# A change to a kernel

A Trainium2 kernel in Tile for eight cores. Each change is traced through the code before it is run; then its result is given, and at the end why.

## The inputs

From the reference program:

~~~python
kernel_name = 'mk_conv_preact_d1_conv_nchw256_8b64b0'
def setup_float32(seed: int = 0):
    np.random.seed(seed)
    _w = jnp.asarray
    def _rec_inputs():
        import jax
        import jax.numpy as jnp
        _gk = jax.random.key(0)
        x = 7.22e-05 + 1 * jax.random.normal(jax.random.fold_in(_gk, 1), (32, 256, 32, 32), jnp.float32)
        return x
    x = _rec_inputs()
    def _L0_conv_setup():
        import jax, jax.numpy as jnp
        import numpy as np
        N_HEADS = 8
        EMBED_C = 256
        OUT_C = 256
        MASK_CENTER = True
        def _to_multihead(t):
            B, C, S = t.shape
            return jnp.transpose(t.reshape(B, N_HEADS, C // N_HEADS, S), (0, 1, 3, 2))
        key = jax.random.key(0)
        ks = jax.random.split(key, 5)
        B, C, H, W = (32, 256, 32, 32)
        x = jax.random.normal(ks[0], (B, C, H, W), dtype=jnp.float32)
        s = 1.0 / np.sqrt(C)
        q_w = jax.random.normal(ks[1], (EMBED_C, C), dtype=jnp.float32) * s
        q_b = jax.random.normal(ks[2], (EMBED_C,), dtype=jnp.float32) * s
        kv_w = jax.random.normal(ks[3], (EMBED_C + OUT_C, C), dtype=jnp.float32) * s
        kv_b = jax.random.normal(ks[4], (EMBED_C + OUT_C,), dtype=jnp.float32) * s
        return {'x': x, 'q_w': q_w, 'q_b': q_b, 'kv_w': kv_w, 'kv_b': kv_b}
    _L0_conv_all = _L0_conv_setup()
    _L0_conv_in = {k: v for k, v in _L0_conv_all.items() if k in ('q_w', 'q_b', 'kv_w', 'kv_b', )}
    del _L0_conv_all
    return {
        "x": x,
        "L0_conv_q_w": _L0_conv_in["q_w"],
        "L0_conv_q_b": _L0_conv_in["q_b"],
        "L0_conv_kv_w": _L0_conv_in["kv_w"],
        "L0_conv_kv_b": _L0_conv_in["kv_b"],
    }
def setup_inputs():
    return {k: jnp.asarray(v).astype(jnp.bfloat16) for k, v in setup_float32(0).items()}
~~~

## The kernel

This version passes the check below.

~~~python
import concourse.bass as bass
import concourse.tile as tile
from concourse import mybir
BF = mybir.dt.bfloat16
F32 = mybir.dt.float32
ALU = mybir.AluOpType
ACTF = mybir.ActivationFunctionType
def input_shard_spec():
    return {"x": (("core_a", "core_b", "hbm"), None, None, None)}
def kernel(tc, ins, outs):
    nc = tc.nc
    x = ins["x"]
    out = outs[0]
    NI = x.shape[0]
    S = 1024
    CH = 256
    NC = S // CH
    xv = x[:, :, :, :].rearrange("b (t p) h w -> b p t (h w)", p=128)
    ov = out[:, :, :, :].rearrange("(r b) (t p) h w -> b t p r (h w)", b=NI, p=128)
    scale = 1.0 / float(32.0) ** 0.5
    from contextlib import ExitStack
    with ExitStack() as es:
        cpool = es.enter_context(tc.sbuf_pool(name="const", bufs=1))
        rpool = es.enter_context(tc.sbuf_pool(name="recv", bufs=1))
        xpool = es.enter_context(tc.sbuf_pool(name="x", bufs=1))
        qkv = es.enter_context(tc.sbuf_pool(name="qkv", bufs=2))
        ppool = es.enter_context(tc.sbuf_pool(name="p", bufs=7))
        wk = es.enter_context(tc.sbuf_pool(name="wk", bufs=2))
        sps = es.enter_context(tc.psum_pool(name="sps", bufs=3))
        ops = es.enter_context(tc.psum_pool(name="ops", bufs=2))
        recv = [[rpool.tile([128, 8, S], BF, name=f"rv{b}_{t}") for t in range(2)] for b in range(NI)]
        cc = es.enter_context(
            tc.collective(
                replica_groups=[list(range(8))],
                shared_outs=[recv[b][t][:] for b in range(NI) for t in range(2)],
                sems=2 * NI - 1 + NC,
            )
        )
        xt = []
        for b in range(NI):
            xt.append(xpool.tile([128, 2, S], BF, name=f"x{b}"))
        nc.sync.dma_start(out=xt[0][:, 0, :], in_=xv[0][:, 0, :])
        nc.scalar.dma_start(out=xt[0][:, 1, :], in_=xv[0][:, 1, :])
        wq = ppool.tile([128, 2, 256], BF, name="wq", tag="pt")
        nc.sync.dma_start(out=wq[:], in_=ins["L0_conv_q_w"][:, :].rearrange("(t p) c -> p t c", p=128))
        wkv = ppool.tile([128, 4, 256], BF, name="wkv", tag="pt")
        nc.sync.dma_start(out=wkv[:], in_=ins["L0_conv_kv_w"][:, :].rearrange("(t p) c -> p t c", p=128))
        bqk = cpool.tile([128, 4], BF, name="bqk")
        nc.sync.dma_start(out=bqk[:, 0:2], in_=ins["L0_conv_q_b"][:].rearrange("(t p) -> p t", p=128))
        nc.sync.dma_start(out=bqk[:, 2:4], in_=ins["L0_conv_kv_b"][0:256].rearrange("(t p) -> p t", p=128))
        bv1 = cpool.tile([1, 256], BF, name="bv1")
        nc.sync.dma_start(out=bv1[:], in_=ins["L0_conv_kv_b"][256:512].rearrange("(o c) -> o c", o=1))
        for b in range(1, NI):
            nc.sync.dma_start(out=xt[b][:], in_=xv[b])
        ones = cpool.tile([128, 128], BF, name="ones")
        nc.vector.memset(ones[:], 1.0)
        ident = cpool.tile([128, 128], BF, name="ident")
        nc.gpsimd.affine_select(out=ident[:], in_=ones[:, :128], pattern=[[-1, 128]], compare_op=ALU.is_equal,
                                fill=0.0, base=0, channel_multiplier=1)
        gtmp = cpool.tile([128, 128], F32, name="gtmp")
        nc.vector.memset(gtmp[:], 0.125)
        gmat = cpool.tile([128, 128], F32, name="gmat")
        nc.gpsimd.affine_select(out=gmat[:], in_=gtmp[:], pattern=[[-8, 16], [0, 8]], compare_op=ALU.is_ge,
                                fill=0.0, base=0, channel_multiplier=1)
        nc.gpsimd.affine_select(out=gmat[:], in_=gmat[:], pattern=[[8, 16], [0, 8]], compare_op=ALU.is_ge,
                                fill=0.0, base=7, channel_multiplier=-1)
        dsel = cpool.tile([128, NC, 32], BF, name="dsel")
        nc.vector.memset(dsel[:], 0.0)
        for c in range(NC):
            nc.vector.memset(dsel[:, c, c : c + 1], 1.0)
        rsel = cpool.tile([128, NC, 4, 32], BF, name="rsel")
        for c in range(NC):
            nc.gpsimd.affine_select(out=rsel[:, c], in_=ones[:, :128].rearrange("p (a b) -> p a b", a=4),
                                    pattern=[[-32, 4], [0, 32]], compare_op=ALU.is_equal,
                                    fill=0.0, base=-c, channel_multiplier=1)
        dinit = cpool.tile([128, CH], F32, name="dinit")
        nc.vector.memset(dinit[:], 1.0)
        for c in range(NC):
            lo = 1 if c == 0 else 0
            nc.gpsimd.affine_select(out=dinit[:, lo:],
                                    in_=dinit[:, lo:], pattern=[[0, CH - lo]], compare_op=ALU.not_equal,
                                    fill=0.0, base=-c, channel_multiplier=1)
            for h in range(1, 4):
                nc.gpsimd.affine_select(out=dinit[:, lo:], in_=dinit[:, lo:], pattern=[[0, CH - lo]],
                                        compare_op=ALU.not_equal, fill=0.0, base=-(c + 32 * h), channel_multiplier=1)
        neghalf = cpool.tile([128, 2], F32, name="neghalf")
        nc.vector.memset(neghalf[:], -0.5)
        wT = cpool.tile([128, 2, 768], BF, name="wT")
        for ct in range(2):
            tp = sps.tile([128, 768], BF, name="tp", tag="S")
            for o in range(6):
                src = wq[:, o, ct * 128 : ct * 128 + 128] if o < 2 else wkv[:, o - 2, ct * 128 : ct * 128 + 128]
                nc.tensor.transpose(tp[:, o * 128 : o * 128 + 128], src, ident[:])
            nc.vector.tensor_copy(wT[:, ct, :], tp[:])
        bvb = cpool.tile([128, 2, 256], BF, name="bvb")
        bp = sps.tile([128, 256], F32, name="bp", tag="S")
        nc.tensor.matmul(bp[:], lhsT=ones[0:1, 0:128], rhs=bv1[:], start=True, stop=True)
        for j in range(2):
            nc.vector.tensor_copy(bvb[:, j, :], bp[:])
        dones = cpool.tile([128, 32], BF, name="dones")
        nc.vector.memset(dones[:], 1.0)
        st_img = {}
        def norm_parts(b):
            D = {"done": set()}
            st_img[b] = D
            def alloc():
                D["stats"] = wk.tile([128, 2, 2, 6], F32, name="stats")
                D["mv"] = wk.tile([128, 2, 2], F32, name="mv")
                D["q"] = [qkv.tile([128, S], BF, name=f"q{t}") for t in range(2)]
                D["k"] = [qkv.tile([128, S], BF, name=f"k{t}") for t in range(2)]
                D["v"] = qkv.tile([128, 8, 256], BF, name="v")
            def st(t, k):
                def f():
                    if t == 0 and k == 0:
                        alloc()
                    nc.vector.bn_stats(D["stats"][:, t, k, :], xt[b][:, t, k * 512 : k * 512 + 512])
                    if k == 1:
                        nc.vector.bn_aggr(D["mv"][:, t, :], D["stats"][:, t, :, :])
                return f
            def chain_a():
                mv = D["mv"]
                sq = wk.tile([128, 2], F32, name="sq")
                nc.vector.tensor_tensor(sq[:], mv[:, :, 0], mv[:, :, 0], ALU.mult)
                nc.vector.scalar_tensor_tensor(mv[:, :, 1], mv[:, :, 1], 1e-5, sq[:], ALU.add, ALU.add)
            def chain_b():
                mv = D["mv"]
                gp = aux()
                nc.tensor.matmul(gp[:, 0:4], lhsT=gmat[:], rhs=mv[:].rearrange("p a b -> p (a b)"), start=True, stop=True)
                gs = wk.tile([128, 2, 2], F32, name="gs")
                D["gs"] = gs
                nc.vector.tensor_copy(gs[:].rearrange("p a b -> p (a b)"), gp[:, 0:4])
                sq2 = wk.tile([128, 2], F32, name="sq2")
                nc.vector.tensor_tensor(sq2[:], gs[:, :, 0], gs[:, :, 0], ALU.mult)
                var = wk.tile([128, 2], F32, name="var")
                nc.vector.tensor_tensor(var[:], gs[:, :, 1], sq2[:], ALU.subtract)
                nc.vector.tensor_scalar(var[:], var[:], 1e-5, None, ALU.max)
                rstd = wk.tile([128, 2], F32, name="rstd")
                D["rstd"] = rstd
                nc.gpsimd.tensor_tensor(rstd[:], var[:], neghalf[:], ALU.pow)
            def xn(n):
                def f():
                    if n == 0:
                        D["nmr"] = wk.tile([128, 2], F32, name="nmr")
                        nc.vector.scalar_tensor_tensor(D["nmr"][:], D["gs"][:, :, 0], -1.0, D["rstd"][:], ALU.mult, ALU.mult)
                        D["xn"] = qkv.tile([128, 2, S], BF, name="xn", bufs=1)
                    sl = slice(n * 512, n * 512 + 512)
                    for t in range(2):
                        nc.vector.tensor_scalar(D["xn"][:, t, sl], xt[b][:, t, sl], D["rstd"][:, t : t + 1],
                                                D["nmr"][:, t : t + 1], ALU.mult, ALU.add)
                return f
            return [st(0, 0), st(0, 1), st(1, 0), st(1, 1), chain_a, chain_b, xn(0), xn(1)]
        def aux():
            return ops.tile([128, 512], F32, name="aux", tag="od")
        def qk(b, which, t, n, eng="v"):
            def f():
                D = st_img[b]
                D["done"].add(("qk"[which], t, n))
                dst = D["q" if which == 0 else "k"][t]
                pp = aux()
                o = which * 256 + t * 128
                sl = slice(n * 512, n * 512 + 512)
                for ct in range(2):
                    nc.tensor.matmul(pp[:], lhsT=wT[:, ct, o : o + 128], rhs=D["xn"][:, ct, sl],
                                     start=(ct == 0), stop=(ct == 1))
                bias = bqk[:, which * 2 + t : which * 2 + t + 1]
                if eng == "v":
                    nc.vector.tensor_scalar(dst[:, sl], pp[:], bias, None, ALU.add)
                else:
                    nc.scalar.activation(dst[:, sl], pp[:], ACTF.Identity, bias=bias)
            return f
        def vv(b, m):
            def f():
                D = st_img[b]
                D["done"].add(("v", m))
                pp = aux()
                for n in range(2):
                    kb = 2 * m + n
                    for ct in range(2):
                        nc.tensor.matmul(pp[:, n * 256 : n * 256 + 256], lhsT=D["xn"][:, ct, kb * 128 : kb * 128 + 128],
                                         rhs=wT[:, ct, 512:768], start=(ct == 0), stop=(ct == 1))
                nc.vector.tensor_tensor(D["v"][:, 2 * m : 2 * m + 2, :], pp[:].rearrange("p (a b) -> p a b", a=2),
                                        bvb[:], ALU.add)
            return f
        def emit_S(b, t, c, j):
            D = st_img[b]
            assert {("k", t, (2 * j + 1) // 4), ("q", t, c // 2)} <= D["done"], (b, t, c, j, D["done"])
            Q, K = D["q"][t], D["k"][t]
            diag = j == c
            w = 384 if diag else 512
            pts = []
            for g in range(2):
                sp = sps.tile([128, 2, 512], F32, name="sp", tag="S")
                for i in range(2):
                    for u in range(2):
                        h = 2 * g + u
                        kb = 2 * j + i
                        r = slice(32 * h, 32 * h + 32)
                        lo, off = (256, 128) if diag and i == 1 else (i * 256, 0)
                        nc.tensor.matmul(sp[:, u, lo : lo + CH - off], lhsT=K[r, kb * 128 : kb * 128 + 128],
                                         rhs=Q[r, c * CH + off : c * CH + CH], start=True, stop=True)
                pt = ppool.tile([128, 2, 512], BF, name="pt")
                nc.scalar.activation(pt[:, :, :w], sp[:, :, :w], ACTF.Exp, scale=scale)
                if diag:
                    v = pt[:].rearrange("p u (i f) -> p u i f", i=2)[:, :, :, :128]
                    nc.gpsimd.affine_select(out=v, in_=v, pattern=[[0, 2], [0, 2], [1, 128]], compare_op=ALU.is_ge,
                                            fill=0.0, base=-1, channel_multiplier=-1)
                pts.append(pt)
            return pts
        cur = {}
        vq, pq, oq = [], [], []
        def emit_PV(slot, pts, now):
            b, t, c, j, first, last, direct = slot
            D = st_img[b]
            assert ("v", j) in D["done"], (b, t, c, j)
            V = D["v"]
            if first:
                cur["od"] = ops.tile([128, 2, CH], F32, name="od", tag="od")
            od = cur["od"]
            diag = j == c
            for kind in range(2):
                for i in range(2):
                    for h in range(4):
                        r = slice(32 * h, 32 * h + 32)
                        if kind == 0:
                            lhsT = V[:, 2 * j + i, 128 * t + 32 * h : 128 * t + 32 * h + 32]
                        else:
                            lhsT = dones[:] if direct else dsel[:, c, :]
                        lo, off = (256, 128) if diag and i == 1 else (i * 256, 0)
                        nc.tensor.matmul(od[r, kind, off:], lhsT=lhsT, rhs=pts[h // 2][:, h % 2, lo : lo + CH - off],
                                         start=(first and kind == 0 and i == 0), stop=(last and kind == 1 and i == 1),
                                         skip_group_check=True, tile_position=(0, 32 * h))
            if not last:
                return
            if direct:
                sl = slice(c * CH, c * CH + CH)
                rd = wk.tile([128, CH], F32, name="rd", tag="rec")
                if c == 0:
                    nc.vector.tensor_scalar(od[:, 1, 0:1], od[:, 1, 0:1], 1.0, None, ALU.add)
                nc.vector.reciprocal(rd[:], od[:, 1, :])
                at = wk.tile([128, CH], BF, name="atd", tag="recb")
                nc.vector.tensor_tensor(at[:], od[:, 0, :], rd[:], ALU.mult)
                ot = wk.tile([128, CH], BF, name="otd", tag="dsb")
                nc.vector.tensor_tensor(ot[:], at[:], xt[b][:, t, sl], ALU.add)
                sem = cc.sems[2 * b + t + c]
                dst = recv[b][t][:, :, sl]
                inc = cc.remote_dma_broadcast_einops(dst, ot[:], remote_sem=sem, repeat="R p f -> S p R f")
                cc.wait_inc(sem, inc, acquire=[dst])
                nc.sync.dma_start(out=ov[b, t][:, :, sl], in_=dst)
                return
            if c == 0:
                D["o", t] = wk.tile([128, NC, CH], BF, name="osb")
                D["d", t] = wk.tile([128, CH], F32, name="dsb")
            osb, dsb = D["o", t], D["d", t]
            nc.vector.tensor_copy(osb[:, c, :], od[:, 0, :])
            nc.vector.tensor_tensor(dsb[:], od[:, 1, :], dinit[:] if c == 0 else dsb[:], ALU.add)
            if c == NC - 1:
                G = {}
                def rcp(n):
                    def f():
                        if n == 0:
                            G["rec"] = wk.tile([128, CH], F32, name="rec")
                            G["recb"] = wk.tile([128, CH], BF, name="recb")
                        sl = slice(n * 128, n * 128 + 128)
                        nc.vector.reciprocal(G["rec"][:, sl], dsb[:, sl])
                        nc.vector.tensor_copy(G["recb"][:, sl], G["rec"][:, sl])
                    return f
                def rpb(n):
                    def f():
                        rp = aux()
                        for i in range(2):
                            nc.tensor.matmul(rp[:, i * 256 : i * 256 + 256],
                                             lhsT=rsel[:, 2 * n + i].rearrange("p a b -> p (a b)"),
                                             rhs=G["recb"][:], start=True, stop=True)
                        o2 = osb[:, 2 * n : 2 * n + 2, :].rearrange("p c f -> p (c f)")
                        nc.vector.tensor_tensor(o2, o2, rp[:], ALU.mult)
                        sl = slice(n * 512, n * 512 + 512)
                        nc.gpsimd.tensor_tensor(o2, o2, xt[b][:, t, sl], ALU.add)
                    return f
                def send():
                    sem = cc.sems[2 * b + t]
                    inc = cc.remote_dma_broadcast_einops(recv[b][t][:], osb[:].rearrange("p c f -> p (c f)"), remote_sem=sem,
                                                         repeat="R p f -> S p R f")
                    cc.wait_inc(sem, inc, acquire=[recv[b][t][:]])
                    nc.sync.dma_start(out=ov[b, t], in_=recv[b][t][:])
                vq[0:0] = [(now + 1, rcp(0), 1.0), (now + 1, rcp(1), 1.0)]
                pq[0:0] = [(now + 4, rpb(0), 0.6), (now + 5, rpb(1), 0.6)]
                oq.append((now + 7, send))
        E = mybir.EngineType
        es.enter_context(tc.manual_schedule(engines={E.PE, E.DVE, E.Activation, E.Pool}))
        slots = []
        for b in range(NI):
            for t in range(2):
                direct = b == NI - 1 and t == 1
                for c in range(NC - 1, -1, -1) if direct else range(NC):
                    order = [c] + list(range(c))
                    for n, j in enumerate(order):
                        slots.append((b, t, c, j, n == 0, n == len(order) - 1, direct))
        parts = norm_parts(0)
        for f in parts[:7]:
            f()
        qk(0, 1, 0, 0)()
        qk(0, 0, 0, 0, "a")()
        extra = {0: [parts[7], vv(0, 0)], 1: [qk(0, 1, 0, 1)], 2: [qk(0, 0, 0, 1), vv(0, 1)], 3: [vv(0, 2)]}
        pq.append((4, vv(0, 3), 0.6))
        pq.extend([(5, qk(0, 1 - i % 2, 1, i // 2), 0.66) for i in range(4)])
        def plan(b, at):
            p = norm_parts(b)
            units = [qk(b, 1, 0, 0), qk(b, 0, 0, 0), vv(b, 0), qk(b, 1, 0, 1), qk(b, 0, 0, 1), vv(b, 1), vv(b, 2),
                     vv(b, 3), qk(b, 1, 1, 0), qk(b, 0, 1, 0), qk(b, 1, 1, 1), qk(b, 0, 1, 1)]
            def after_a():
                p[4]()
                pq.insert(0, (clock[0] + 2, after_b, 0.4))
            def after_b():
                p[5]()
                vq.insert(0, (clock[0] + 1, p[6], 0.5))
                vq.insert(1, (clock[0] + 1, last_xn, 0.5))
            def last_xn():
                p[7]()
                pq.extend([(clock[0] + 1, f, 0.65) for f in units])
            vq.extend([(at + i, f, 0.7) for i, f in enumerate(p[:4])])
            vq.append((at + 4, after_a, 0.2))
        LAG = 2
        pend = []
        load, clock = [0.0], [0]
        def pump(n, used):
            clock[0] = n
            load[0] = max(0.0, load[0] + used - 1.8)
            def take(q):
                for e in q:
                    if e[0] <= n:
                        q.remove(e)
                        e[1]()
                        load[0] += e[2] if len(e) > 2 else 0.0
                        return True
                return False
            if load[0] < 1.5:
                take(pq)
            while load[0] < 0.9 and take(vq):
                pass
            while take(oq):
                pass
        n = 0
        for slot in slots + [None] * LAG:
            if slot is not None:
                if n % 20 == (4 if n < 20 else 1) and n // 20 + 1 < NI:
                    plan(n // 20 + 1, n)
                b, t, c, j = slot[:4]
                pend.append((slot, emit_S(b, t, c, j)))
            used = 0.0
            if len(pend) > LAG or slot is None:
                sl = pend.pop(0)
                emit_PV(*sl, n)
                used = 0.67 if sl[0][5] else 0.0
            for f in extra.get(n, []):
                f()
            pump(n, used)
            n += 1
        while pq or vq or oq:
            pump(n, 0.0)
            n += 1
~~~

## The check

Each version is built for the chip and then run in the instruction-level simulator with its race detector on. The run must end, and the outputs must be finite and agree with the reference within bounds. A version can fail by a data race, a semaphore race, a deadlock, NaN or inf, wrong values, a read of memory that it has not written, or a refusal by the build. The simulator fills memory that was never written with NaN and refuses most reads of bytes that still belong to an earlier tile. Tile gives a tile its slot at its first write; tiles of one tag take their slots in the order in which the code first writes them, while other ready work may be reordered; a deadlock over slots is found when the kernel is built. The race detector takes semaphore waits and drains, with what follows from them, as order. Queue order serves between TensorE's matmuls and transposes, except in the row-tile case below; on another engine it does not order a compute instruction's write after an earlier compute instruction's read, whatever the distance. It also counts as data races, when nothing orders them, two engines on one PSUM bank and 32-partition quadrant, reads included; two matmuls from different row tiles of one tiling mode into one bank and quadrant; and two Pool instructions in which different Q7 cores both read or both write the same 16 partitions, the cores being counted from each operand's start partition. A wait on an engine's compute instruction covers its earlier compute instructions. Most reads of SBUF or PSUM bytes last written under another tensor's name are refused, padding included.

## Change 1, to the kernel above

~~~diff
--- before.py
+++ after.py
@@ -33,7 +33,7 @@
             tc.collective(
                 replica_groups=[list(range(8))],
                 shared_outs=[recv[b][t][:] for b in range(NI) for t in range(2)],
-                sems=2 * NI - 1 + NC,
+                sems=2 * NI - 2 + 2 * NC,
             )
         )
         xt = []
@@ -241,7 +241,7 @@
                 nc.vector.tensor_tensor(at[:], od[:, 0, :], rd[:], ALU.mult)
                 ot = wk.tile([128, CH], BF, name="otd", tag="dsb")
                 nc.vector.tensor_tensor(ot[:], at[:], xt[b][:, t, sl], ALU.add)
-                sem = cc.sems[2 * b + t + c]
+                sem = cc.sems[2 * b + NC * t + c]
                 dst = recv[b][t][:, :, sl]
                 inc = cc.remote_dma_broadcast_einops(dst, ot[:], remote_sem=sem, repeat="R p f -> S p R f")
                 cc.wait_inc(sem, inc, acquire=[dst])
@@ -282,16 +282,16 @@
                                                          repeat="R p f -> S p R f")
                     cc.wait_inc(sem, inc, acquire=[recv[b][t][:]])
                     nc.sync.dma_start(out=ov[b, t], in_=recv[b][t][:])
-                vq[0:0] = [(now + 1, rcp(0), 1.0), (now + 1, rcp(1), 1.0)]
-                pq[0:0] = [(now + 4, rpb(0), 0.6), (now + 5, rpb(1), 0.6)]
-                oq.append((now + 7, send))
+                vq[0:0] = [(now, rcp(0), 1.0), (now, rcp(1), 1.0)]
+                pq[0:0] = [(now + 3, rpb(0), 0.6), (now + 4, rpb(1), 0.6)]
+                oq.append((now + 5, send))
         E = mybir.EngineType
         es.enter_context(tc.manual_schedule(engines={E.PE, E.DVE, E.Activation, E.Pool}))
         slots = []
         for b in range(NI):
             for t in range(2):
-                direct = b == NI - 1 and t == 1
-                for c in range(NC - 1, -1, -1) if direct else range(NC):
+                direct = b == NI - 1
+                for c in range(NC):
                     order = [c] + list(range(c))
                     for n, j in enumerate(order):
                         slots.append((b, t, c, j, n == 0, n == len(order) - 1, direct))
@@ -350,7 +350,7 @@
             if len(pend) > LAG or slot is None:
                 sl = pend.pop(0)
                 emit_PV(*sl, n)
-                used = 0.67 if sl[0][5] else 0.0
+                used = (2.3 if sl[0][6] else 0.67) if sl[0][5] else 0.0
             for f in extra.get(n, []):
                 f()
             pump(n, used)
~~~

### Trace

1. Hunks, in order.
 - (a) `sems=2 * NI - 2 + 2 * NC`: the semaphore count.
 - (b) `cc.sems[2 * b + NC * t + c]`: the semaphore index of a direct send.
 - (c) `rcp`, `rpb` and `send` become due at now, now+3/now+4 and now+5. This touches tiles `rec`, `recb`, `dsb`, `osb`, and `aux` in PSUM tag `od`.
 - (d) `direct` covers both t of the last image, with c ascending. This touches tags `rec`, `recb`, `dsb`, and `recv[3][0]`.
 - (e) `used` becomes 2.3 for the last slot of a direct c. It alters only `load`, and so the order in which `pump` emits work.

2. Semaphores. With 32 images over 8 cores, NI=4 and NC=4, so the count is 8-2+8=14. Whole sends use 2b+t for b=0..2, giving 0..5. Direct sends use 6+4t+c: 6..9 for t=0 and 10..13 for t=1. All 14 are distinct and the last is 13. Does any wait meet two increments? No: each index has one send and one `cc.wait_inc`.

3. Direct path for t=0. `dst = recv[b][t][:, :, sl]` and `ov[b, t][:, :, sl]` take both indices, and the four c slices cover 1024 columns. At c=0, query 0 has no permitted key; `if c == 0` adds 1.0 to that denominator, for either t. `lhsT=dones[:] if direct` fills 32 rows per head, so the reciprocal has no empty row. The values are right.

4. Ascending c at t=1 needs q and k halves no earlier than t=0 needs its own. Whether they are emitted in time depends on `pump`, run below.

5. Slots per image number 20. Per t, the last slots are 0, 2, 5, 9 (mod 10). With `LAG = 2`, their PV falls at n mod 10 = 2, 4, 7, 1. `pump` sets `load = max(0, load + used - 1.8)`, takes one `pq` entry if load is below 1.5, then `vq` entries while load is below 0.9. So `pq` goes before `vq` within a trip.

6. First trips of the new timing. n=11: rcp(0) and rcp(1) are due at 11, rpb at 14 and 15. Load is 0; `pq` has nothing ready; rcp(0) brings load to 1.0. n=12: load 0, rcp(1). n=13: xn and last_xn. n=14: rpb(0); n=15: rpb(1). Both halves precede the reader.

7. Middle trips. n=21: `pq` gives vv(1,1) (0.65), then rcp(0), load 1.65. n=22: 1.65+0.67-1.8=0.52, vv(1,2), 1.17. n=23: 0, vv(1,3), 0.65, rcp(1). n=24: rpb(0). rcp(1) leads by one trip.
 n=31: after_b 0.4, then rcp(0), 1.4. n=32: 0.27, xn and last_xn, 1.27. n=33: first unit, then rcp(1). n=34: rpb(0). In order again.
 n=41..44 repeats 21..24, and n=51..54 repeats 31..34. These non-direct trips carry used=0.67 or 0.

8. State before the last image. Units for b=3 go out as k00 at 53, rpb at 54 and 55, q00 at 56, vv0 at 57, k01 at 58, q01 at 59, vv1 at 60. Slot 60 at n=60 finds its q and k. After n=60 load is 0.65; `pq` holds vv2, vv3 and the four t=1 units.

9. Transition from whole to direct. n=61 is the PV of slot 59, last of b=2, t=1, not direct. It pushes rcp(0), rcp(1) at 61, rpb at 64 and 65, send at 66. Load: 0.65+0.67-1.8 is below 0, so 0. `pq` gives vv2 (0.65); `vq` gives rcp(0), load 1.65. rcp(1) stays queued.

10. n=62 is slot 60: b=3, t=0, c=0, both first and last, direct. used=2.3, so load=1.65+2.3-1.8=2.15. Neither queue is served.
 n=63: used=0, load 0.35. rpb(0) is not due, so `pq` gives vv3, load 1.0. `while load[0] < 0.9` fails, so rcp(1) is still queued.

11. n=64 is slot 62, last of c=1: load=1.0+2.3-1.8, which is 1.5 up to rounding. If rounding puts it below 1.5, `take(pq)` emits rpb(0) now. If not, nothing goes out. In both cases `vq` is refused.
 n=65, second case: load max(0, 1.5-1.8)=0, and `take(pq)` runs first, so rpb(0) is emitted there, ahead of rcp(1). Rounding therefore does not matter: rpb(0) precedes rcp(1) in the code.

12. Does rpb(0) need what rcp(1) writes? rcp(n) writes `G["recb"][:, sl]` with `sl = slice(n * 128, n * 128 + 128)`. rcp(0) covers columns 0..127 and allocates the tile. rpb(0) issues `rhs=G["recb"][:]`, all 256 columns. Columns 128..255 of this `recb` have no write before that matmul. Tile derives dependencies from accesses already traced, so a later rcp(1) becomes a write after the read, not its producer. The slot last held an earlier tile of tag `recb`, so those bytes carry another tile's data. The matmul reads them, and the check refuses that.

13. Is a slot deadlock met first? At n=62 and n=64 direct PVs take tiles of tags `rec`, `recb`, `dsb` (two slots each) while b=2, t=1 still holds one of each. At n=64 `rd` and `at` need a second slot. c=0's `rd` was last read by the `at` multiply and c=0's `at` by the `ot` add, both earlier on the same engine. Slots come from a free pool, so those can be reused. `ot` at n=64 needs c=0's `ot`, released by its broadcast, which depends on that `ot` and on earlier work. No cycle follows, unless slots were handed out in strict rotation; then `rd` would wait for rcp(1), later in DVE order.

14. Remaining places. vv2 at 61 and vv3 at 63 precede their PVs at n=65 and n=68. The t=1 units queue behind rpb(0) and rpb(1) and must be out by slot 70. Even if one came late, the assertion would concern that later emission; the fault of step 12 already stands. PSUM `od` tiles keep their two slots and their readers.

15. Weighing. Semaphores and the direct arithmetic hold. The certain fault is the ordering produced by `used` 2.3: rcp(1) of b=2, t=1 is starved at n=62, 63 and 64, and rpb(0) overtakes it, reading the unwritten half of `recb`. It follows from Python emission order, so it occurs on every schedule. A slot deadlock is a lesser possibility. The forecast is a refused read of memory that this tile never wrote.

Verdict before the run: it reads memory that it has not written, or goes out of bounds (chance of passing: 4 in 100).

### Result

The version read memory that it had not written, or went out of bounds.

~~~text
concourse.bass_interp.WorkerFailure: Worker process crashed during simulation: 1 (exit code 1), 2 (exit code 1), 3 (exit code 1), 4 (exit code 1), 5 (exit code 1), 6 (exit code 1), 7 (exit code 1), 8 (exit code 1)
Worker 1 raised RuntimeError: Attempt to read data for sbuf tensor recb_2611 (id: 236) accessed memory that's potentially conflicting with
- recb_1839 (line 262, id: 174)
(The other workers' errors are in this exception's `raised`, and on stderr.)
~~~

## Trying a fix

Steps 11 and 12 hold: `recb_2611` is the `recb` that rpb(0) reads before rcp(1) fills its upper half, and `recb_1839`, from line 262, is the tag's earlier tile. A repair has to place both `rcp` halves before `rpb` where the direct load begins.

~~~diff
--- before.py
+++ after.py
@@ -283,6 +283,10 @@
                     cc.wait_inc(sem, inc, acquire=[recv[b][t][:]])
                     nc.sync.dma_start(out=ov[b, t], in_=recv[b][t][:])
-                vq[0:0] = [(now, rcp(0), 1.0), (now, rcp(1), 1.0)]
-                pq[0:0] = [(now + 3, rpb(0), 0.6), (now + 4, rpb(1), 0.6)]
+                if b == NI - 2 and t == 1:
+                    for f in (rcp(0), rcp(1), rpb(0), rpb(1)):
+                        f()
+                else:
+                    vq[0:0] = [(now, rcp(0), 1.0), (now, rcp(1), 1.0)]
+                    pq[0:0] = [(now + 3, rpb(0), 0.6), (now + 4, rpb(1), 0.6)]
                 oq.append((now + 5, send))
         E = mybir.EngineType
~~~

At n=61 all of `recb` is written before either rpb, and its last reader precedes every direct tile of that tag. The send at 66 still follows rpb(1). Then `pq` emits vv2 at 61, vv3 at 62 and the t=1 units at 63 to 66, before slot 70. Earlier images keep the order traced. The remaining risk is a second fault in the direct t=0 path that this read hid. Chance of passing: 88 in 100.

The patched version passed the check.

The run confirms that emitting both `rcp` and both `rpb` units at once for b=2, t=1 removes the refused read; the patched version was not run on a chip. The patch cures the fault for that tile. It gives up the staggering of these four units over later trips, and their cost no longer enters `load`. The `else` branch still ties the other five whole-send halves by trip and `load` alone, so the same order should be secured there.

## Why change 1 failed

The rule that decides the case, that most reads of bytes still belonging to an earlier tile are refused, is the check's, and the message shows it for this read. In the failing version only due trips and `load` tie `rpb` to `rcp`. In the passing kernel `used` of 0.67 let `rcp(1)` out in time.

A chip would be harmed: by the code the matmul uses another tile's reciprocals. Not run there.

The trace in hindsight. The forecast was right. Steps 10 to 12 decided it. Step 14 is wrong on two side points. By the assertion in `emit_S` only the first halves of q and k for t=1 must be out by slot 70; the second halves are first needed at slot 73, where c is 2. And a late unit would have raised that assertion while the kernel was being built, before any simulated read, so step 12 alone did not settle the result; replayed, the first halves go out before slot 70 and the second before slot 73. In step 7 the trips 41 to 44 repeat 21 to 24 in `load` and in the order of `rcp` and `rpb`, but not in the other units: `pq` gives `vv(2, 2)`, `vv(2, 3)` and a k half of t=1 at 41 to 43, where 21 to 23 gave `vv(1, 1)` to `vv(1, 3)`. The forecast does not turn on that. Step 13 left a doubt that rested on a guess about how slots are handed out, "strict rotation". The message comes from the simulation, so the build of the failing version found no slot deadlock, though `rcp(1)` came there after the direct PVs of n=62 and n=64. The patched version emits it at n=61 and so does not test that point.

To carry over. When a change alters a cost or a due trip that governs emission queues in a hand-scheduled kernel, replay the queues at the switch-over and check that each consumer is emitted or queued behind its last producer rather than at a fixed trip number, above all where the consumer reads a whole tile that two units fill by halves.
